# A change to a kernel

A Trainium2 kernel in raw Bass. Each change is traced through the code before it is run; then its result is given, and at the end why.

## The inputs

From the reference program:

~~~python
kernel_name = 'mk_gps_d2_gnn_r16_b4cb25'
~~~

The reference program's inputs, by name, type and shape:

~~~text
x: float32 [6250, 256]
src: int32 [106250]
dst: int32 [106250]
L0_gnn_W: float32 [256, 8, 32]
L0_gnn_att_src: float32 [8, 32]
L0_gnn_att_dst: float32 [8, 32]
L0_gnn_bias: float32 [256]
L0_mix_Wqkv: float32 [768, 256]
L0_mix_ln1_g: float32 [256]
L0_mix_ln1_b: float32 [256]
L0_mix_W1: float32 [256, 256]
L0_mix_b1: float32 [256]
L0_mix_W2: float32 [256, 256]
L0_mix_b2: float32 [256]
L0_mix_ln2_g: float32 [256]
L0_mix_ln2_b: float32 [256]
L0_ffn_router_w: float32 [8, 256]
L0_ffn_w1: float32 [8, 256, 256]
L0_ffn_b1: float32 [8, 256]
L0_ffn_w2: float32 [8, 256, 256]
L0_ffn_b2: float32 [8, 256]
L1_gnn_W1: float32 [4, 64, 256]
L1_gnn_a1: float32 [4, 128]
L1_gnn_W2: float32 [256, 256]
L1_gnn_a2: float32 [512]
L1_mix_W_qkv: float32 [256, 768]
L1_mix_b_qkv: float32 [768]
L1_mix_W_out: float32 [256, 256]
L1_mix_b_out: float32 [256]
L1_ffn_W1: float32 [256, 1024]
L1_ffn_b1: float32 [1024]
L1_ffn_Wg: float32 [1024, 8]
L1_ffn_bg: float32 [8]
L1_ffn_Wd: float32 [8, 1024, 256]
L1_ffn_bd: float32 [8, 256]
~~~

## The kernel

This version passes the check below. Parts that the changes do not touch are left out, as marked.

~~~python
from contextlib import ExitStack
import numpy as np
import concourse.bass as bass
from concourse import mybir
F32 = mybir.dt.float32
I32 = mybir.dt.int32
U32 = mybir.dt.uint32
BF16 = mybir.dt.bfloat16
ALU = mybir.AluOpType
ACT = mybir.ActivationFunctionType
AX = mybir.AxisListType
N = 6250
NB = 49
NP = NB * 128
LAST = N - 48 * 128
E = 106250
NT = 832
NS = NT + 48
NSP = 896
NW = 37
BIG = 1e30
ENGINES = ("sync", "scalar", "vector", "tensor", "gpsimd")
class Queues:
    def __init__(self, nc, ctx):
        self.nc, self.ctx = nc, ctx
        self.q = {e: [] for e in ENGINES}
        self.n_sems = 0
        self.sem = {}
        self.count = {}
        self.dmas = []
        self.phase("p")
    def new_sem(self, name):
        self.n_sems += 1
        return self.ctx.enter_context(self.nc.semaphore(f"{name}_{self.n_sems}"))
    def phase(self, name, engines=ENGINES):
        for e in engines:
            self.sem[e] = self.new_sem(f"{name}_{e}")
            self.count[e] = 0
    def op(self, eng, fns, *waits):
        if not isinstance(fns, (list, tuple)):
            fns = [fns]
        self.count[eng] += 1
        self.q[eng].append(([w for w in waits if w], fns, self.sem[eng], 1))
        return (self.sem[eng], self.count[eng])
    def free(self, eng, fn):
        self.q[eng].append(([], [fn], None, 0))
    def last(self, eng):
        return (self.sem[eng], self.count[eng]) if self.count[eng] else None
    def dma(self, eng, slot, fn, *waits):
        slot.n += 16
        self.q[eng].append(([w for w in waits if w], [fn], slot.sem, 16))
        return (slot.sem, slot.n)
    def barrier(self, name, *slots, pool=True):
        engines = ENGINES if pool else ENGINES[:-1]
        marks = [self.last(e) for e in engines] + [(s.sem, s.n) for s in slots if s.n]
        for e in engines:
            self.q[e].append(([m for m in marks if m], [], None, 0))
        self.phase(name, engines)
    def play(self, eng, e):
        seen = {}
        for waits, fns, sem, inc in self.q[eng]:
            for s, v in waits:
                if seen.get(id(s), 0) < v:
                    e.wait_ge(s, v)
                    seen[id(s)] = v
            for f in fns:
                r = f(e)
            if inc:
                r.then_inc(sem, inc)
class Slot:
    def __init__(self, Q, name):
        self.sem, self.n = Q.new_sem(name), 0
class Ring:
    def __init__(self, aps):
        self.aps, self.i = aps, 0
        self.freed = [() for _ in aps]
    def get(self):
        k = self.i % len(self.aps)
        self.i += 1
        assert self.freed[k] is not None, "a buffer is still in use"
        w, self.freed[k] = self.freed[k], None
        return k, self.aps[k], w
    def free(self, k, *tokens):
        self.freed[k] = tokens
def pipeline(gens):
    gens, live = list(gens), []
    while gens or live:
        if gens:
            live.append(gens.pop(0))
        for g in list(live):
            try:
                next(g)
            except StopIteration:
                live.remove(g)
class Arena:
    def __init__(self, t, size):
        self.t, self.size, self.at = t, size, 0
    def reset(self, at=0):
        self.at = at
    def take(self, *shape, dt=F32):
        n = int(np.prod(shape))
        words = n if dt in (F32, I32, U32) else (n + 1) // 2
        words += words % 2
        assert self.at + words <= self.size, (self.at, words, self.size)
        v = self.t[:, self.at:self.at + words]
        self.at += words
        if dt != F32:
            v = v.bitcast(dt)
        v = v[:, 0:n]
        if len(shape) == 2:
            v = v.rearrange("p (a b) -> p a b", b=shape[1])
        elif len(shape) == 3:
            v = v.rearrange("p (a b c) -> p a b c", b=shape[1], c=shape[2])
        return v
def program(nc, A, out, debug=None):
    ctx = ExitStack()
    with ctx:
        def sb(name, shape, dt=F32):
            return ctx.enter_context(nc.sbuf_tensor(name, shape, dt))
        Q = Queues(nc, ctx)
        op, dma = Q.op, Q.dma
        X = sb("X", [128, NB, 256])
        ART = sb("AR", [128, 33500])
        AR = Arena(ART, 33500)
        ident = sb("ident", [128, 128])
        iota_n = sb("iota_n", [128, 128])
        iota8 = sb("iota8", [128, 8])
        ones = sb("ones", [128, 8])
        hmask = sb("hmask", [128, 132])
        eps = sb("eps", [128, 1])
        REL = sb("REL", [128, NSP])
        SRCI = sb("SRCI", [128, NSP], I32)
        HI = sb("HI", [128, NSP])
        WORDS = sb("WORDS", [1, NW], I32)
        iota_p = sb("iota_p", [128, 1])
        ADS = sb("ADS", [128, NB * 8])
        ASS = sb("ASS", [128, NB])
        FAX = sb("FAX", [128, 392])
        rows4 = sb("rows4", [1, 4, 128])
        MV = sb("MV", [128, NB, 2])
        RS = sb("RS", [128, NB])
        BN = sb("BN", [128, 8, 6])
        banks = [ctx.enter_context(nc.psum_tensor(f"ps{i}", [128, 512], F32)) for i in range(8)]
        def scratch(name, shape, dt=F32):
            return nc.dram_tensor(name, shape, dt, kind="Internal").ap()
        D_se = scratch("D_se", (NT, 128), I32)
        D_de = scratch("D_de", (NT, 128), I32)
        D_b = scratch("D_b", (7, 128), I32)
        D_rel = scratch("D_rel", (NSP, 128))
        D_lo = scratch("D_lo", (NSP, 128))
        D_key = scratch("D_key", (NSP * 128 + 2, 1))
        D_h = scratch("D_h", (NP, 256))
        D_as8 = scratch("D_as8", (NP, 8))
        D_z = scratch("D_z", (NP, 256))
        D_as4 = scratch("D_as4", (NP, 4))
        D_z2 = scratch("D_z2", (NP, 256))
        slots = [Slot(Q, f"d{i}") for i in range(12)]
        wslots = [Slot(Q, f"w{i}") for i in range(4)]
        D_xt = scratch("D_xt", (NP, 260))
        D_idx = scratch("D_idx", (NP, 1), I32)
        oslot8 = [Slot(Q, f"o{i}") for i in range(8)]
        ARK = sb("ARK", [128, 256])
        O0 = sb("O0", [128, NB])
        gslots = [Slot(Q, f"g{i}") for i in range(12)]
        def copy_act(o, i):
            return lambda e: e.activation(o, i, ACT.Copy)
        def tt(o, a, b, f):
            return lambda e: e.tensor_tensor(o, a, b, f)
        def ts(o, a, s1, s2, f1, f2=None):
            if f2 is None:
                return lambda e: e.tensor_scalar(o, a, s1, None, f1)
            return lambda e: e.tensor_scalar(o, a, s1, s2, f1, f2)
        def stt(o, a, s, b, f1, f2):
            return lambda e: e.scalar_tensor_tensor(out=o, in0=a, scalar=s, in1=b, op0=f1, op1=f2)
        def rcp(o, i):
            return lambda e: e.reciprocal(o, i)
        def top8(o, i):
            return lambda e: e.max(o, i)
        def top8_at(o, v, i):
            return lambda e: e.max_index(o, v, i)
        def gelu(o, i, b):
            return lambda e: e.activation(o, i, ACT.Gelu, bias=b)
        def cp(o, i):
            return lambda e: e.tensor_copy(o, i)
        def mm(o, l, r, start=True, stop=True):
            return lambda e: e.matmul(o, l, r, start=start, stop=stop)
        def tr(o, i, k=128):
            return lambda e: e.transpose(o, i, ident[0:k, 0:k])
        def chain(*fns):
            t = None
            for f in fns:
                t = op("vector", f, Q.last("vector"))
            return t
        class Loader:
            def __init__(self):
                self.toks = []
            def load(self, o, i):
                s = slots[len(self.toks) % len(slots)]
                self.toks.append(dma("sync", s, lambda e: e.dma_start(o, i), (s.sem, s.n) if s.n else None))
                return self.toks[-1]
        L = Loader()
        w_edge = [dma("sync", slots[0], lambda e: e.dma_start(D_se.rearrange("t e -> (t e)")[0:E].rearrange("(a b) -> a b", a=10), A["src"].rearrange("(a b) -> a b", a=10))),
                  dma("sync", slots[1], lambda e: e.dma_start(D_de.rearrange("t e -> (t e)")[0:E].rearrange("(a b) -> a b", a=10), A["dst"].rearrange("(a b) -> a b", a=10)))]
        m0 = op("vector", lambda e: e.memset(X[:, NB - 1, :], 0.0))
        wx = [dma("sync", slots[2], lambda e: e.dma_start(X[:, 0:48, :], A["x"][0:6144, :].rearrange("(b p) f -> p b f", p=128))),
              dma("sync", slots[3], lambda e: e.dma_start(X[0:LAST, 48, :], A["x"][6144:N, :]), m0)]
        AR.reset()
        padi = AR.take(2, 246, dt=I32)
        sval = AR.take(7)
        gi = AR.take(NT, dt=I32)
        gf = AR.take(NT)
        it = AR.take(NT)
# ... lines 213 to 216 left out
        tsi = AR.take(7, dt=I32)
        bsf = AR.take(7)
        bsi = AR.take(7, dt=I32)
        b128 = AR.take(7)
        guard = AR.take(2)
        seven = AR.take(8)
        di = AR.take(7, 128, dt=I32)
        si = AR.take(7, 128, dt=I32)
        df = AR.take(7, 128)
        sf = AR.take(7, 128)
        rel = AR.take(7, 128)
        key = AR.take(7, 128)
        vm = AR.take(7, 128)
        hi_, lo_ = AR.take(7, 128, dt=I32), AR.take(7, 128, dt=I32)
        hf, lf = AR.take(7, 128), AR.take(7, 128)
        bi, bf, dl, pw, wf = AR.take(NSP + 2, dt=I32), AR.take(NSP + 2), AR.take(NW * 24), AR.take(NW * 24), AR.take(NW)
        c1 = op("gpsimd", [lambda e: e.memset(ident[:, :], 0.0), lambda e: e.memset(padi[:, 0, :], 0),
                           lambda e: e.memset(padi[:, 1, :], NP - 1), lambda e: e.memset(eps[:, :], 1e-5),
                           lambda e: e.memset(ones[:, :], 1.0), lambda e: e.memset(guard[:, :], -7.0),])
        op("vector", lambda e: e.memset(hmask[:, :], 0.0))
        op("vector", [(lambda h: lambda e: e.memset(hmask[32 * h:32 * h + 32, 32 * h:32 * h + 32], 1.0))(h) for h in range(4)]
           + [(lambda h: lambda e: e.memset(hmask[32 * h:32 * h + 32, 128 + h:129 + h], 1.0))(h) for h in range(4)], Q.last("vector"))
        c2 = op("gpsimd", [lambda e: e.affine_select(out=ident[:, :], in_=ident[:, :], compare_op=ALU.not_equal, fill=1.0, base=0, pattern=[[-1, 128]], channel_multiplier=1)]
                + [lambda e: e.iota(iota_n[:, :], pattern=[[1, 128]], base=0, channel_multiplier=0, allow_small_or_imprecise_dtypes=True),
                   lambda e: e.iota(iota_p[:, :], pattern=[[0, 1]], base=0, channel_multiplier=1, allow_small_or_imprecise_dtypes=True),
                   lambda e: e.iota(iota8[:, :], pattern=[[1, 8]], base=0, channel_multiplier=0, allow_small_or_imprecise_dtypes=True),
                   lambda e: e.iota(sval[:, :], pattern=[[128, 7]], base=0, channel_multiplier=1, allow_small_or_imprecise_dtypes=True),
                   lambda e: e.iota(it[:, :], pattern=[[1, NT]], base=0, channel_multiplier=0, allow_small_or_imprecise_dtypes=True)], c1)
        w_edge += [dma("sync", slots[4], lambda e: e.dma_start(D_se.rearrange("t e -> (t e)")[E:NT * 128].unsqueeze(0), padi[0:1, 0, :]), c1),
                   dma("sync", slots[5], lambda e: e.dma_start(D_de.rearrange("t e -> (t e)")[E:NT * 128].unsqueeze(0), padi[0:1, 1, :]), c1),
                   dma("sync", slots[6], lambda e: e.dma_start(D_key[0:1, :], guard[0:1, 0:1]), c1),
                   dma("sync", slots[7], lambda e: e.dma_start(D_key[NSP * 128 + 1:NSP * 128 + 2, :], guard[0:1, 0:1]), c1)]
        wg = dma("sync", slots[8], lambda e: e.dma_start(gi[0:1, :], D_de[:, 127:128].rearrange("t a -> a t")), *w_edge)
        op("vector", lambda e: e.tensor_scalar(gi[0:1, :], gi[0:1, :], 7, None, ALU.logical_shift_right), wg, c2)
# ... lines 251 to 254 left out
        g = op("vector", lambda e: e.memset(orow[:, :], 1.0), g)
        p = op("tensor", [mm(banks[0][:, 0:416], orow[0:1, :], gf[0:1, 0:416]), mm(banks[1][:, 0:416], orow[0:1, :], gf[0:1, 416:832])], g)
        op("vector", [cp(gb[:, 0:416], banks[0][:, 0:416]), cp(gb[:, 416:832], banks[1][:, 0:416])], p)
        for j in range(7):
            chain(ts(gm[:, :], gb[:, :], sval[:, j:j + 1], None, ALU.is_lt),
                  (lambda j: lambda e: e.tensor_reduce(cnt[:, j:j + 1], gm[:, :], AX.X, ALU.add))(j))
        t = chain(ts(tsf[:, :], cnt[:, :], float(NT - 1), None, ALU.min), cp(tsi[:, :], tsf[:, :]),
                  tt(bsf[:, :], sval[:, :], cnt[:, :], ALU.subtract), cp(bsi[:, :], bsf[:, :]),
                  ts(b128[:, :], bsf[:, :], 128.0, None, ALU.mult))
        wb = dma("sync", slots[9], lambda e: e.dma_start(D_b.rearrange("j p -> p j"), bsi[:, :]), t)
        wb = dma("sync", slots[10], lambda e: e.dma_start(bi[0:1, 1:NSP + 1], D_b.rearrange("j p -> (j p)").unsqueeze(0)), wb)
        wp = dma("sync", slots[11], lambda e: e.dma_start(pw[0:1, :], A["pow2"].unsqueeze(0)))
        op("vector", cp(bf[0:1, 1:NSP + 1], bi[0:1, 1:NSP + 1]), wb)
        op("vector", lambda e: e.memset(bf[0:1, 0:1], 0.0))
        op("vector", tt(dl[0:1, :], bf[0:1, 1:NW * 24 + 1], bf[0:1, 0:NW * 24], ALU.subtract), Q.last("vector"), wp)
        chain(tt(dl[0:1, :], dl[0:1, :], pw[0:1, :], ALU.mult),
              lambda e: e.tensor_reduce(wf[0:1, :], dl[0:1, :].rearrange("p (w i) -> p w i", i=24), AX.X, ALU.add),
              cp(WORDS[0:1, :], wf[0:1, :]))
        for j in range(7):
            a = dma("gpsimd", gslots[0], (lambda j: lambda e: e.indirect_dma_start(
                out=di[:, j, :], out_offset=None, in_=D_de, in_offset=bass.IndirectOffsetOnAxis(ap=tsi[:, j:j + 1], axis=0)))(j), t, (gslots[0].sem, gslots[0].n), *w_edge)
            b = dma("gpsimd", gslots[1], (lambda j: lambda e: e.indirect_dma_start(
                out=si[:, j, :], out_offset=None, in_=D_se, in_offset=bass.IndirectOffsetOnAxis(ap=tsi[:, j:j + 1], axis=0)))(j), t, (gslots[1].sem, gslots[1].n))
            op("vector", cp(df[:, j, :], di[:, j, :]), a)
            u = chain(ts(rel[:, j, :], df[:, j, :], b128[:, j:j + 1], None, ALU.subtract))
            v = op("vector", cp(sf[:, j, :], si[:, j, :]), b)
            op("vector", ts(hi_[:, j, :], si[:, j, :], 7, None, ALU.logical_shift_right))
            op("vector", ts(lo_[:, j, :], si[:, j, :], 127, None, ALU.bitwise_and))
            op("vector", [cp(hf[:, j, :], hi_[:, j, :]), cp(lf[:, j, :], lo_[:, j, :])], Q.last("vector"))
            k = chain(ts(vm[:, j, :], rel[:, j, :], -0.5, None, ALU.is_gt),
                      stt(vm[:, j, :], rel[:, j, :], 127.5, vm[:, j, :], ALU.is_lt, ALU.mult),
                      stt(key[:, j, :], df[:, j, :], 1.0, vm[:, j, :], ALU.add, ALU.mult),
                      ts(key[:, j, :], key[:, j, :], -1.0, None, ALU.add))
            dma("sync", slots[0], (lambda j: lambda e: e.dma_start(
                D_key[1 + j * 16384:1 + (j + 1) * 16384, :].rearrange("(s e) a -> s (e a)", e=128), key[:, j, :]))(j), k, (slots[0].sem, slots[0].n))
            for q, D_t, T in ((2, D_rel, rel), (3, D_lo, lf)):
                dma("sync", slots[q], (lambda D_t, T, j: lambda e: e.dma_start(D_t[128 * j:128 * j + 128, :], T[:, j, :]))(D_t, T, j), k, (slots[q].sem, slots[q].n))
            c = slice(128 * j, 128 * j + 128)
            pe = op("tensor", [tr(banks[2][:, 0:128], rel[:, j, :]), tr(banks[2][:, 128:256], sf[:, j, :]), tr(banks[2][:, 256:384], hf[:, j, :])], k, v)
            op("vector", [cp(REL[:, c], banks[2][:, 0:128]), cp(SRCI[:, c], banks[2][:, 128:256]), cp(HI[:, c], banks[2][:, 256:384])], pe)
        for b in range(NB):
            op("vector", (lambda b: lambda e: e.bn_stats(BN[:, b % 8, :], X[:, b, :]))(b), wx[0] if b < 48 else wx[1], wx[1], Q.last("vector"))
            op("vector", (lambda b: lambda e: e.bn_aggr(MV[:, b, :], BN[:, b % 8, :]))(b), Q.last("vector"))
        Q.barrier("t0", *slots, *gslots)
        def stats():
            for b in range(NB):
                op("vector", (lambda b: lambda e: e.bn_stats(BN[:, b % 8, :], X[:, b, :]))(b), Q.last("vector"))
                op("vector", (lambda b: lambda e: e.bn_aggr(MV[:, b, :], BN[:, b % 8, :]))(b), Q.last("vector"))
        def rstd():
            a = op("scalar", lambda e: e.activation(RS[:, :], MV[:, :, 1], ACT.Sqrt, bias=eps[:, 0:1]), Q.last("vector"))
            return op("vector", lambda e: e.reciprocal(RS[:, :], RS[:, :]), a)
        def ring(n, *shape):
            return Ring([AR.take(*shape) for _ in range(n)])
        def xn_of(o, b):
            return ts(o, X[:, b, :], MV[:, b, 0:1], RS[:, b:b + 1], ALU.subtract, ALU.mult)
        def transposed(src_of, dstT, r_x, r_ps, *w):
            toks = [None] * NB
            def one(b):
                k, xt, fw = r_x.get()
                v = op("vector", src_of(b, xt), *fw, *w)
                yield
                kp, ps, fp = r_ps.get()
                pe = op("tensor", [tr(ps[:, 0:128], xt[:, 0:128]), tr(ps[:, 128:256], xt[:, 128:256])], v, *fp)
                r_x.free(k, pe)
                yield
                a = op("scalar", copy_act(dstT[:, :, 128 * b:128 * b + 128], ps[:, 0:256].rearrange("p (k t) -> p k t", k=2)), pe)
                r_ps.free(kp, a)
                toks[b] = a
            pipeline(one(b) for b in range(NB))
            return toks
        def att_columns(WA, base, W_view, a_src, a_dst, H, L):
            D = 256 // H
            tmp = AR.take(256)
            wb = AR.take(2, 256)
            t = [L.load(wb[:, 0, :], a_src.partition_broadcast(128)), L.load(wb[:, 1, :], a_dst.partition_broadcast(128))]
            r = None
            for k in range(2):
                for n in range(2):
                    op("vector", tt(tmp[:, :], W_view[:, k, 0:256], wb[:, n, :], ALU.mult), *L.toks, Q.last("vector"))
                    r = chain((lambda k, n: lambda e: e.tensor_reduce(WA[:, k, base + n * H:base + (n + 1) * H], tmp[:, :].rearrange("p (h d) -> p h d", h=H), AX.X, ALU.add))(k, n))
            return r
        def tables(XT, toks, WA, H, D_row, D_as, ADS, r_o, r_ps, wslots, *w):
            def one(b):
                kp, ps, fp = r_ps.get()
                pe = op("tensor", [mm(ps[:, 0:256 + 2 * H], XT[:, k, 128 * b:128 * b + 128], WA[:, k, 0:256 + 2 * H], k == 0, k == 1) for k in range(2)], toks[b], *w, *fp)
                yield
                ko, o, fo = r_o.get()
                a = op("scalar", [copy_act(o[:, 0:256 + H], ps[:, 0:256 + H]), copy_act(ADS[:, b * H:b * H + H], ps[:, 256 + H:256 + 2 * H])], pe, *fo)
                r_ps.free(kp, a)
                yield
                s = wslots[b % len(wslots)]
                rows = slice(128 * b, 128 * b + 128)
                t = [dma("sync", s, lambda e: e.dma_start(D_row[rows, :], o[:, 0:256]), a),
                     dma("sync", s, lambda e: e.dma_start(D_as[rows, :], o[:, 256:256 + H]), a)]
                r_o.free(ko, t[-1])
            pipeline(one(b) for b in range(NB))
        def ln_tile(src, dst, g, bb, sm, *w):
            op("vector", lambda e: e.bn_stats(sm[:, 0:6], src), *w, Q.last("vector"))
            v = chain(lambda e: e.bn_aggr(sm[:, 6:8], sm[:, 0:6]))
            yield v
            a = op("scalar", lambda e: e.activation(sm[:, 8:9], sm[:, 7:8], ACT.Sqrt, bias=eps[:, 0:1]), v)
            yield a
            op("vector", lambda e: e.reciprocal(sm[:, 9:10], sm[:, 8:9]), a)
            v = chain(ts(dst, src, sm[:, 6:7], sm[:, 9:10], ALU.subtract, ALU.mult),
                      tt(dst, dst, g, ALU.mult), tt(dst, dst, bb, ALU.add))
            yield v
        regs = {}
        def block_of(e, name, s, scale, words=None, most=48):
            words = WORDS if words is None else words
            if name not in regs:
                regs[name] = [e.alloc_register(f"{name}_{r}") for r in ("at", "word", "bit")]
            at_, word, bit = regs[name]
            if s == 0:
                e.reg_mov(at_, 0)
            if s % 24 == 0:
                e.reg_load(word, words[0:1, s // 24:s // 24 + 1])
            e.reg_alu(bit, word, 1, ALU.bitwise_and)
            e.reg_alu(word, word, 1, ALU.logical_shift_right)
            e.reg_mul(bit, bit, scale)
            e.reg_add(at_, at_, bit)
            return e.snap(at_, min_val=0, max_val=most * scale)
        EDGE = ART[:, 26332:33500]
        def place(H, C, J, s):
            return EDGE[:, (s % J * C + s // J) * H:(s % J * C + s // J + 1) * H]
        def gather_scores(H, C, J, D_as):
            for s in range(NSP):
                g = gslots[s % 12]
                dma("gpsimd", g, (lambda s: lambda e: e.indirect_dma_start(
                    out=place(H, C, J, s), out_offset=None, in_=D_as,
                    in_offset=bass.IndirectOffsetOnAxis(ap=SRCI[:, s:s + 1], axis=0)))(s))
            return [(g.sem, g.n) for g in gslots]
        def onehots(D_t, r_b, r_t, slot0, use):
            def one(q):
                kb, rb, fb = r_b.get()
                sl = slots[slot0 + q % len(r_b.aps)]
                w = dma("sync", sl, lambda e: e.dma_start(rb, D_t[8 * q:8 * q + 8, :].rearrange("s e -> (s e)").partition_broadcast(128)), *fb, (sl.sem, sl.n))
                yield
                kt, st, ft = r_t.get()
                v = op("vector", ts(st, rb, iota_p[:, 0:1], None, ALU.is_equal), w, *ft)
                r_b.free(kb, v)
                yield
                for i in range(8):
                    pe = use(8 * q + i, st[:, 128 * i:128 * i + 128], v)
                r_t.free(kt, pe)
            pipeline(one(q) for q in range(NSP // 8))
        def gnn(H, C, J, slope, D_row, name, gathered):
            W = J * 128
            assert C * H == 128 and C * J == NSP
            YW = 256 + H
            CH = 448 // (J * H)
            AR.reset()
            SC = AR.take(7168)
            ADV = SC[:, 0:NSP * H] if H > 1 else SC[:, 1024:1024 + NSP]
            B2 = AR.take(7170)
            at_ = AR.at
            r_b, r_t = ring(4, 1024), ring(2, 1024)
            AR.reset(at_)
            FA = AR.take(7168, dt=BF16)
            FB = AR.take(7168, dt=BF16)
            SC, B2w, FA, FB = SC[:, 0:W], B2[:, 0:W], FA[:, 0:W], FB[:, 0:W]
            B1 = EDGE[:, 0:W]
            E1 = EDGE[:, 0:NSP * H]
            sm = AR.take(8)
            row = rows4
            ad_by_chunk = ADV.rearrange("p (j c h) -> p c j h", j=J, h=H)
            by_chunk = E1.rearrange("p (j c h) -> p c j h", j=J, h=H)
            KW = B2[:, 0:W + 2]
            win = bass.AP(D_key.tensor, D_key.offset, [[W, C], [0, H], [1, W + 2]])
            wk = dma("sync", slots[8], lambda e: e.dma_start(KW, win))
            ASV = None
            if H == 1:
                ASV = SC
                mk = FAX
                r_p = Ring(banks[2:6])
                box = {}
                def use(s, st, v):
                    if s % 8 == 0:
                        box["k"], box["ps"], box["w"] = r_p.get()
                    ps = box["ps"]
                    pe = op("tensor", mm(ps[:, 49 * (s % 8):49 * (s % 8) + 49], st, ASS[:, :]), v, *box["w"])
                    if s % 8 == 7:
                        op("vector", tt(mk[:, :].rearrange("p (s b) -> p s b", b=49), iota_n[:, 0:49].unsqueeze(1).to_broadcast([128, 8, 49]),
                                        HI[:, s - 7:s + 1].unsqueeze(2).to_broadcast([128, 8, 49]), ALU.is_equal), Q.last("vector"))
                        op("vector", tt(mk[:, :], mk[:, :], ps[:, 0:392], ALU.mult), pe, Q.last("vector"))
                        v = chain((lambda s: lambda e: e.tensor_reduce(ASV[:, s - 7:s + 1], mk[:, :].rearrange("p (s b) -> p s b", b=49), AX.X, ALU.add))(s))
                        r_p.free(box["k"], v)
                    return pe
                onehots(D_lo, r_b, r_t, 0, use)
            r_p = Ring(banks[0:2])
            acc_ = {}
            def use2(s, st, v):
                i = s % (448 // H)
                if i == 0:
                    acc_["k"], acc_["ps"], acc_["w"] = r_p.get()
                ps = acc_["ps"]
                box = []
                if s < NS:
                    Q.free("tensor", lambda e: box.append(block_of(e, "pe", s, H)))
                def f(e):
                    if s < NS:
                        return e.matmul(ps[:, H * i:H * i + H], st, ADS[:, bass.ds(box[0], H)], start=True, stop=True)
                    return e.matmul(ps[:, H * i:H * i + H], st, ADS[:, 48 * H:49 * H], start=True, stop=True)
                pe = op("tensor", f, v, *acc_["w"])
                if i == 448 // H - 1:
                    c0 = s // (448 // H) * CH
                    a_ = op("scalar", copy_act(ad_by_chunk[:, c0:c0 + CH, :, :], ps[:, 0:448].rearrange("p (c j h) -> p c j h", j=J, h=H)), pe)
                    r_p.free(acc_["k"], a_)
                return pe
            onehots(D_rel, r_b, r_t, 4, use2)
            if H == 1:
                v = op("vector", tt(by_chunk[:, :, :, 0], ad_by_chunk[:, :, :, 0], ASV[:, 0:NSP].rearrange("p (c j) -> p c j", j=J), ALU.add), Q.last("scalar"), Q.last("vector"))
            else:
                v = op("vector", tt(E1, E1, ADV, ALU.add), *gathered, Q.last("scalar"))
            v = chain(stt(E1, E1, slope, E1, ALU.mult, ALU.max))
            rp = Ring(banks[0:6])
            for j0 in range(0, J, 4):
                nj = min(4, J - j0)
                kp, ps, fp = rp.get()
                pe = op("tensor", [tr(ps[:, 128 * i:128 * i + 128], E1[:, 128 * (j0 + i):128 * (j0 + i) + 128]) for i in range(nj)], v, *fp)
                a = op("scalar", copy_act(SC[:, 128 * j0:128 * (j0 + nj)], ps[:, 0:128 * nj]), pe)
                rp.free(kp, a)
            op("vector", tt(FA, KW[:, 1:W + 1], KW[:, 0:W], ALU.is_equal), wk, v, Q.last("tensor"))
            v = op("vector", tt(FB, KW[:, 1:W + 1], KW[:, 2:W + 2], ALU.is_equal))
            for F in (FA, FB):
                op("vector", ts(F, F, -1.0, BIG, ALU.add, ALU.mult), v)
            def segscan(o, x, F, rev):
                d = (lambda ap: ap[:, ::-1]) if rev else (lambda ap: ap)
                end = 0 if rev else W - 1
                scan = lambda init: (lambda e: e.tensor_tensor_scan(d(o), d(F), d(x), init, ALU.add, ALU.max))
                v = chain(lambda e: e.tensor_reduce(sm[:, 1:2], F, AX.X, ALU.min))
                op("vector", scan(-BIG), v, Q.last("scalar"))
                v = chain(cp(sm[:, 0:1], o[:, end:end + 1]))
                pe = op("tensor", [tr(banks[7][0:1, 0:128], sm[:, 0:1]), tr(banks[7][0:1, 128:256], sm[:, 1:2])], v)
                r = lambda i: row[0:1, i, :]
                op("vector", [cp(r(0).rearrange("p (h c) -> p h c", h=H), banks[7][0:1, 0:128].rearrange("p (c h) -> p h c", h=H)),
                              cp(r(1).rearrange("p (h c) -> p h c", h=H), banks[7][0:1, 128:256].rearrange("p (c h) -> p h c", h=H)),
                              lambda e: e.memset(r(3), -BIG)], pe)
                hc = r(2).rearrange("p (h c) -> p h c", h=H)
                ch = r(3).rearrange("p (c h) -> p h c", h=H)
                v = chain(lambda e: e.tensor_tensor_scan(d(r(2)), d(r(1)), d(r(0)), -BIG, ALU.add, ALU.max),
                          cp(ch[:, :, 0:C - 1], hc[:, :, 1:C]) if rev else cp(ch[:, :, 1:C], hc[:, :, 0:C - 1]))
                pe = op("tensor", mm(banks[7][:, 256:257], row[0:1, 3, :], ones[0:1, 0:1]), v)
                op("vector", cp(sm[:, 2:3], banks[7][:, 256:257]), pe)
                return chain(scan(sm[:, 2:3]))
            segscan(B1, SC, FA, False)
            segscan(B2w, B1, FB, True)
            v = chain(tt(SC, SC, B2w, ALU.subtract))
            a = op("scalar", lambda e: e.activation(SC, SC, ACT.Exp), v)
            for j0 in range(0, J, 4):
                nj = min(4, J - j0)
                kp, ps, fp = rp.get()
                pe = op("tensor", [tr(ps[:, 128 * i:128 * i + 128], SC[:, 128 * (j0 + i):128 * (j0 + i) + 128]) for i in range(nj)], a, *fp)
                a2 = op("scalar", copy_act(E1[:, 128 * j0:128 * (j0 + nj)], ps[:, 0:128 * nj]), pe)
                rp.free(kp, a2)
            Q.barrier(name + "b", *slots, *gslots)
            AR.reset()
            Yf = AR.take(NB * YW)
            G = ring(10, 256)
            M = ring(4, 256)
            S = ring(4, 128)
            rp = Ring(banks[0:8])
            state = {"y": op("vector", lambda e: e.memset(Yf, 0.0))}
            def step(s):
                kg, gt, fg = G.get()
                sl = gslots[s % 10]
                gk = dma("gpsimd", sl, lambda e: e.indirect_dma_start(
                    out=gt[:, :], out_offset=None, in_=D_row,
                    in_offset=bass.IndirectOffsetOnAxis(ap=SRCI[:, s:s + 1], axis=0)), *fg)
                for _ in range(6):
                    yield
                kS, st, fS = S.get()
                ee = place(H, C, J, s)
                if H == 1:
                    w = v = op("vector", ts(st[:, :], iota_n[:, :], REL[:, s:s + 1], ee, ALU.is_equal, ALU.mult), *fS)
                    mt, w, sums = gt, gk, ones[:, 0:1]
                else:
                    kM, mt, fM = M.get()
                    op("vector", ts(st[:, :], iota_n[:, :], REL[:, s:s + 1], None, ALU.is_equal), *fS)
                    w = v = op("vector", tt(mt[:, :].rearrange("p (h d) -> p h d", h=H), gt[:, :].rearrange("p (h d) -> p h d", h=H),
                                            ee.unsqueeze(2).to_broadcast([128, H, 256 // H]), ALU.mult), gk, *fM)
                    G.free(kg, v)
                    sums = ee
                kp, ps, fp = rp.get()
                pe = op("tensor", [mm(ps[:, 0:256], st[:, :], mt[:, :]), mm(ps[:, 256:YW], st[:, :], sums)], v, w, *fp)
                S.free(kS, pe)
                if H == 1:
                    G.free(kg, pe)
                else:
                    M.free(kM, pe)
                for _ in range(4):
                    yield
                box = []
                Q.free("vector", lambda e: box.append(block_of(e, "dve", s, YW)))
                def add(e):
                    o = Yf[:, bass.ds(box[0], YW)]
                    return e.tensor_tensor(o, ps[:, 0:YW], o, ALU.add)
                v = op("vector", add, pe, state["y"])
                state["y"] = v
                rp.free(kp, v)
            pipeline(step(s) for s in range(NS))
            Y = Yf.rearrange("p (b n) -> p b n", b=NB)
            den = AR.take(NB, H)
            v = chain(ts(den[:, :, :], Y[:, :, 256:YW], 1e-16, None, ALU.add), rcp(den[:, :, :], den[:, :, :]))
            for b in range(NB):
                v2 = op("vector", tt(Y[:, b, 0:256].rearrange("p (h d) -> p h d", h=H), Y[:, b, 0:256].rearrange("p (h d) -> p h d", h=H),
                                     den[:, b, :].unsqueeze(2).to_broadcast([128, H, 256 // H]), ALU.mult), v)
            Q.barrier(name + "c", *gslots)
            return Y[:, :, 0:256]
        rstd()
        AR.reset()
        XT = AR.take(2, NP)
        WA = AR.take(2, 272)
# ... lines 567 to 571 left out
        KVB = AR.take(2, 132)
        L = Loader()
# ... lines 574 to 579 left out
        L.load(b1c[:, :], A["L0_mix_b1"].rearrange("(k p) -> p k", p=128))
        mark = AR.at
        wa = att_columns(WA, 256, WA, A["ga_s0"], A["ga_d0"], 8, L)
        rp = Ring(banks[0:4])
        toks = transposed(lambda b, o: xn_of(o, b), XT, ring(3, 256), rp, Q.last("vector"))
        tables(XT, toks, WA, 8, D_h, D_as8, ADS, ring(4, 272), rp, wslots, wa)
        Q.barrier("mix0a", *slots, *wslots)
        gathered = gather_scores(8, 16, 56, D_as8)
        AR.reset(mark)
        rk, rv, re = ring(4, 256), ring(4, 2, 130), ring(4, 256)
        m1 = op("vector", [(lambda r: lambda e: e.memset(r[:, :, 128:130], 1.0))(r) for r in rv.aps])
        rp = Ring(banks[0:4])
        acc = []
        def kv_tile(b):
            K = 128 if b < 48 else LAST
            kp, ps, fp = rp.get()
            pe = op("tensor", [mm(ps[:, 0:512], XT[:, k, 128 * b:128 * b + 128], Wkv[:, k, 256:768], k == 0, k == 1) for k in range(2)], *fp)
            yield
            ke, e_, fe = re.get()
            kk, kt, fk = rk.get()
            kv, vt, fv = rv.get()
            v = op("vector", ts(e_[:, :], ps[:, 0:256], 0.0, None, ALU.min), pe, *fe)
            a2 = op("scalar", copy_act(vt[:, :, 0:128], ps[:, 256:512].rearrange("p (j n) -> p j n", j=2)), v, *fv, m1)
            a = op("scalar", lambda e: e.activation(e_[:, :], e_[:, :], ACT.Exp), v)
            yield
            v = op("vector", stt(kt[:, :], ps[:, 0:256], 0.0, e_[:, :], ALU.max, ALU.add), a, *fk)
            rp.free(kp, v, a2)
            re.free(ke, v)
# ... lines 608 to 627 left out
        rp = Ring(banks[0:8])
# ... lines 629 to 709 left out
        Y = gnn(8, 16, 56, 0.2, D_h, "g0", gathered)
        AR.reset(NB * 264)
        bg = AR.take(256)
        L = Loader()
# ... lines 714 to 724 left out
        RW = AR.take(2, 8)
# ... lines 726 to 728 left out
        XT = AR.take(2, NP)
        OUT = AR.take(4, 256)
        L = Loader()
# ... lines 732 to 735 left out
        rp = Ring(banks[0:8])
        toks = transposed(lambda b, o: xn_of(o, b), XT, rx, rp, Q.last("vector"))
        sm = ring(4, 64)
        COMB = AR.take(NB, 8)
# ... lines 740 to 742 left out
        def softmax8(ps, s_, pe, *w):
            v = op("vector", lambda e: e.tensor_reduce(s_[:, 8:9], ps, AX.X, ALU.max), pe, *w)
            v = chain(ts(s_[:, 9:10], s_[:, 8:9], -1.0, None, ALU.mult))
            a = op("scalar", lambda e: e.activation(s_[:, 0:8], ps, ACT.Exp, bias=s_[:, 9:10], accum_out=s_[:, 10:11]), v)
            op("vector", lambda e: e.reciprocal(s_[:, 11:12], s_[:, 10:11]), a)
            return chain(ts(s_[:, 0:8], s_[:, 0:8], s_[:, 11:12], None, ALU.mult)), a
# ... lines 749 to 768 left out
        rp = Ring(banks[0:8])
# ... lines 770 to 788 left out
        rp = Ring(banks[0:8])
# ... lines 790 to 822 left out
        XT = AR.take(2, NP)
        WA = AR.take(2, 264)
# ... lines 825 to 828 left out
        L = Loader()
# ... lines 830 to 834 left out
        KV = AR.take(2, 256)
        mark = AR.at
        wa = att_columns(WA, 256, WA, A["ga_s1"], A["ga_d1"], 4, L)
        rp = Ring(banks[0:4])
        toks = transposed(lambda b, o: xn_of(o, b), XT, ring(3, 256), rp, Q.last("vector"))
        tables(XT, toks, WA, 4, D_z, D_as4, ADS, ring(4, 264), rp, wslots, wa)
        Q.barrier("mix1a", *slots, *wslots)
        gathered = gather_scores(4, 32, 28, D_as4)
        AR.reset(mark)
        rp = Ring(banks[0:4])
# ... lines 845 to 847 left out
        def centered_square(kv, sq, sm, v, b):
            v = op("vector", lambda e: e.tensor_reduce(sm[:, 0:1], kv[:, 0:256], AX.X, ALU.add), v)
            v = chain(ts(sm[:, 0:1], sm[:, 0:1], -1.0 / 256, None, ALU.mult))
            a = op("scalar", lambda e: e.activation(sq[:, 0:256], kv[:, 0:256], ACT.Square, bias=sm[:, 0:1], accum_out=sm[:, 1:2]), v)
            op("vector", ts(sm[:, 2:3], sm[:, 1:2], 1e-7, None, ALU.add), a)
            return chain(lambda e: e.reciprocal(sm[:, 3:4], sm[:, 2:3]), ts(sq[:, 0:256], sq[:, 0:256], sm[:, 3:4], None, ALU.mult))
        def kv1(b):
            K = 128 if b < 48 else LAST
# ... lines 856 to 881 left out
        rp = Ring(banks[0:8])
# ... lines 883 to 933 left out
        Y = gnn(4, 32, 28, 0.01, D_z, "g1", gathered)
        AR.reset(NB * 260)
        WA = AR.take(2, 258)
        L = Loader()
# ... lines 938 to 943 left out
        rp = Ring(banks[0:8])
# ... lines 945 to 973 left out
        Y = gnn(1, 128, 7, 0.01, D_z2, "g2", ())
# ... lines 975 to 983 left out
        NE = NB + 7
        NG = NE // 4
# ... lines 986 to 991 left out
        L = Loader()
# ... lines 993 to 996 left out
        LD = [dma("sync", wslots[0], lambda e: e.dma_start(bd[0:1, :], A["L1_ffn_bd"].rearrange("e n -> (e n)").unsqueeze(0)), (wslots[0].sem, wslots[0].n))]
# ... lines 998 to 1008 left out
        rp = Ring(banks[0:8])
# ... lines 1010 to 1060 left out
        O, PF, BS = AR.take(NB, 8), AR.take(NB, 8), AR.take(8, NB)
        CUM, TE = AR.take(8 * NB), AR.take(8, NB)
# ... lines 1063 to 1072 left out
        IDG = AR.take(NE, dt=I32)
        assert AR.at <= 33500
        wpw = dma("sync", slots[0], lambda e: e.dma_start(pw1[0:1, :], A["pow2"][0:72].unsqueeze(0)), (slots[0].sem, slots[0].n))
        IT = dict(allow_small_or_imprecise_dtypes=True)
# ... lines 1077 to 1080 left out
        EI = aux[:, :, 3]
# ... lines 1082 to 1101 left out
        END = CUM[:, :].rearrange("p (e b) -> p e b", b=NB)[:, 0:7, NB - 1]
# ... lines 1103 to 1134 left out
        XA = Arena(X[:, :, :].rearrange("p b f -> p (b f)"), NB * 256)
# ... lines 1136 to 1143 left out
        rp = Ring(banks[0:8])
        oslots = []
        def ffn1(q):
# ... lines 1147 to 1173 left out
            for i in range(4):
# ... lines 1175 to 1178 left out
                kp, ps, fp = rp.get()
                def bias_mm(e, ps=ps, box=box):
                    return e.matmul(ps[:, 0:256], orow1[0:1, :], bd[0:1, bass.ds(box[0], 256)], start=True, stop=False)
                def e_mm(m, i=i, ps=ps, box=box):
                    return lambda e: e.matmul(ps[:, 0:256], h[:, m, 128 * i:128 * i + 128], Wd[:, m, bass.ds(box[0], 256)], start=False, stop=(m == 7))
                pe = op("tensor", [bias_mm] + [e_mm(m) for m in range(8)], a2, vo, *fp)
# ... lines 1185 to 1212 left out
    def _(e):
        Q.play("sync", e)
    @block.scalar
    def _(e):
        Q.play("scalar", e)
    @block.vector
    def _(e):
        Q.play("vector", e)
    @block.tensor
    def _(e):
        Q.play("tensor", e)
    @block.gpsimd
    def _(e):
        Q.play("gpsimd", e)
def kernel(debug=None, **inputs):
# ... lines 1228 to 1251 left out
    for k, v in arrays.items():
        v = _np.ascontiguousarray(v)
        fed[f"in_{k}"] = v
        args[k] = nc.dram_tensor(f"in_{k}", v.shape, _mybir.dt.from_np(v.dtype), kind="ExternalInput").ap()
    out = nc.dram_tensor("out_0", (N, 256), _mybir.dt.float32, kind="ExternalOutput").ap()
# ... lines 1257 to 1260 left out
~~~

## The check

Each version is built for the chip and then run in the instruction-level simulator with its race detector on. The run must end, and the outputs must be finite and agree with the reference within bounds. A version can fail by a data race, a semaphore race, a deadlock, NaN or inf, wrong values, a read of memory that it has not written, or a refusal by the build. The simulator fills memory that was never written with NaN and refuses most reads of bytes that still belong to an earlier tile.

## Change 1, to the kernel above

~~~diff
--- before.py
+++ after.py
@@ -135,6 +135,8 @@
         iota_p = sb("iota_p", [128, 1])
         ADS = sb("ADS", [128, NB * 8])
         ASS = sb("ASS", [128, NB])
+        AD3 = [sb(f"AD3_{i}", [128, NB * 8], BF16) for i in range(3)]
+        AS3 = [sb(f"AS3_{i}", [128, NB], BF16) for i in range(3)]
         FAX = sb("FAX", [128, 392])
         rows4 = sb("rows4", [1, 4, 128])
         MV = sb("MV", [128, NB, 2])
@@ -146,8 +148,8 @@
         D_se = scratch("D_se", (NT, 128), I32)
         D_de = scratch("D_de", (NT, 128), I32)
         D_b = scratch("D_b", (7, 128), I32)
-        D_rel = scratch("D_rel", (NSP, 128))
-        D_lo = scratch("D_lo", (NSP, 128))
+        D_rel = scratch("D_rel", (NSP, 128), BF16)
+        D_lo = scratch("D_lo", (NSP, 128), BF16)
         D_key = scratch("D_key", (NSP * 128 + 2, 1))
         D_h = scratch("D_h", (NP, 256))
         D_as8 = scratch("D_as8", (NP, 8))
@@ -229,6 +231,7 @@
         vm = AR.take(7, 128)
         hi_, lo_ = AR.take(7, 128, dt=I32), AR.take(7, 128, dt=I32)
         hf, lf = AR.take(7, 128), AR.take(7, 128)
+        relb, lob = AR.take(7, 128, dt=BF16), AR.take(7, 128, dt=BF16)
         bi, bf, dl, pw, wf = AR.take(NSP + 2, dt=I32), AR.take(NSP + 2), AR.take(NW * 24), AR.take(NW * 24), AR.take(NW)
         c1 = op("gpsimd", [lambda e: e.memset(ident[:, :], 0.0), lambda e: e.memset(padi[:, 0, :], 0),
                            lambda e: e.memset(padi[:, 1, :], NP - 1), lambda e: e.memset(eps[:, :], 1e-5),
@@ -287,7 +290,8 @@
                       ts(key[:, j, :], key[:, j, :], -1.0, None, ALU.add))
             dma("sync", slots[0], (lambda j: lambda e: e.dma_start(
                 D_key[1 + j * 16384:1 + (j + 1) * 16384, :].rearrange("(s e) a -> s (e a)", e=128), key[:, j, :]))(j), k, (slots[0].sem, slots[0].n))
-            for q, D_t, T in ((2, D_rel, rel), (3, D_lo, lf)):
+            k = op("vector", [cp(relb[:, j, :], rel[:, j, :]), cp(lob[:, j, :], lf[:, j, :])], k)
+            for q, D_t, T in ((2, D_rel, relb), (3, D_lo, lob)):
                 dma("sync", slots[q], (lambda D_t, T, j: lambda e: e.dma_start(D_t[128 * j:128 * j + 128, :], T[:, j, :]))(D_t, T, j), k, (slots[q].sem, slots[q].n))
             c = slice(128 * j, 128 * j + 128)
             pe = op("tensor", [tr(banks[2][:, 0:128], rel[:, j, :]), tr(banks[2][:, 128:256], sf[:, j, :]), tr(banks[2][:, 256:384], hf[:, j, :])], k, v)
@@ -374,15 +378,22 @@
             e.reg_add(at_, at_, bit)
             return e.snap(at_, min_val=0, max_val=most * scale)
         EDGE = ART[:, 26332:33500]
+        def split3(x, parts, tmp, *w):
+            v = op("vector", cp(parts[0], x), *w)
+            v = chain(tt(tmp, x, parts[0], ALU.subtract), cp(parts[1], tmp), tt(tmp, tmp, parts[1], ALU.subtract), cp(parts[2], tmp))
+            return v
         def place(H, C, J, s):
             return EDGE[:, (s % J * C + s // J) * H:(s % J * C + s // J + 1) * H]
         def gather_scores(H, C, J, D_as):
-            for s in range(NSP):
-                g = gslots[s % 12]
-                dma("gpsimd", g, (lambda s: lambda e: e.indirect_dma_start(
+            toks = []
+            for n in range(NSP):
+                s = n % C * J + n // C
+                g = gslots[n % 12]
+                t = dma("gpsimd", g, (lambda s: lambda e: e.indirect_dma_start(
                     out=place(H, C, J, s), out_offset=None, in_=D_as,
                     in_offset=bass.IndirectOffsetOnAxis(ap=SRCI[:, s:s + 1], axis=0)))(s))
-            return [(g.sem, g.n) for g in gslots]
+                toks.append(t)
+            return toks
         def onehots(D_t, r_b, r_t, slot0, use):
             def one(q):
                 kb, rb, fb = r_b.get()
@@ -404,13 +415,12 @@
             CH = 448 // (J * H)
             AR.reset()
             SC = AR.take(7168)
+            B2 = AR.take(7170)
             ADV = SC[:, 0:NSP * H] if H > 1 else SC[:, 1024:1024 + NSP]
-            B2 = AR.take(7170)
-            at_ = AR.at
-            r_b, r_t = ring(4, 1024), ring(2, 1024)
-            AR.reset(at_)
             FA = AR.take(7168, dt=BF16)
             FB = AR.take(7168, dt=BF16)
+            r_b = Ring([AR.take(1024, dt=BF16) for _ in range(5)])
+            r_t = Ring([AR.take(1024, dt=BF16) for _ in range(4)])
             SC, B2w, FA, FB = SC[:, 0:W], B2[:, 0:W], FA[:, 0:W], FB[:, 0:W]
             B1 = EDGE[:, 0:W]
             E1 = EDGE[:, 0:NSP * H]
@@ -420,7 +430,14 @@
             by_chunk = E1.rearrange("p (j c h) -> p c j h", j=J, h=H)
             KW = B2[:, 0:W + 2]
             win = bass.AP(D_key.tensor, D_key.offset, [[W, C], [0, H], [1, W + 2]])
-            wk = dma("sync", slots[8], lambda e: e.dma_start(KW, win))
+            wk = dma("sync", slots[10], lambda e: e.dma_start(KW, win))
+            split3(ADS[:, 0:NB * H], [t[:, 0:NB * H] for t in AD3], SC[:, 0:NB * H])
+            if H == 1:
+                split3(ASS[:, :], [t[:, :] for t in AS3], SC[:, 0:NB], Q.last("vector"))
+            op("vector", tt(FA, KW[:, 1:W + 1], KW[:, 0:W], ALU.is_equal), wk)
+            v = op("vector", tt(FB, KW[:, 1:W + 1], KW[:, 2:W + 2], ALU.is_equal))
+            for F in (FA, FB):
+                op("vector", ts(F, F, -1.0, BIG, ALU.add, ALU.mult), v)
             ASV = None
             if H == 1:
                 ASV = SC
@@ -431,7 +448,7 @@
                     if s % 8 == 0:
                         box["k"], box["ps"], box["w"] = r_p.get()
                     ps = box["ps"]
-                    pe = op("tensor", mm(ps[:, 49 * (s % 8):49 * (s % 8) + 49], st, ASS[:, :]), v, *box["w"])
+                    pe = op("tensor", [mm(ps[:, 49 * (s % 8):49 * (s % 8) + 49], st, AS3[n][:, :], n == 0, n == 2) for n in range(3)], v, *box["w"])
                     if s % 8 == 7:
                         op("vector", tt(mk[:, :].rearrange("p (s b) -> p s b", b=49), iota_n[:, 0:49].unsqueeze(1).to_broadcast([128, 8, 49]),
                                         HI[:, s - 7:s + 1].unsqueeze(2).to_broadcast([128, 8, 49]), ALU.is_equal), Q.last("vector"))
@@ -450,33 +467,30 @@
                 box = []
                 if s < NS:
                     Q.free("tensor", lambda e: box.append(block_of(e, "pe", s, H)))
-                def f(e):
-                    if s < NS:
-                        return e.matmul(ps[:, H * i:H * i + H], st, ADS[:, bass.ds(box[0], H)], start=True, stop=True)
-                    return e.matmul(ps[:, H * i:H * i + H], st, ADS[:, 48 * H:49 * H], start=True, stop=True)
-                pe = op("tensor", f, v, *acc_["w"])
+                def f(n):
+                    return lambda e: e.matmul(ps[:, H * i:H * i + H], st, AD3[n][:, bass.ds(box[0], H)] if s < NS else AD3[n][:, 48 * H:49 * H],
+                                              start=n == 0, stop=n == 2)
+                pe = op("tensor", [f(0), f(1), f(2)], v, *acc_["w"])
                 if i == 448 // H - 1:
                     c0 = s // (448 // H) * CH
                     a_ = op("scalar", copy_act(ad_by_chunk[:, c0:c0 + CH, :, :], ps[:, 0:448].rearrange("p (c j h) -> p c j h", j=J, h=H)), pe)
                     r_p.free(acc_["k"], a_)
                 return pe
-            onehots(D_rel, r_b, r_t, 4, use2)
+            onehots(D_rel, r_b, r_t, 5, use2)
             if H == 1:
                 v = op("vector", tt(by_chunk[:, :, :, 0], ad_by_chunk[:, :, :, 0], ASV[:, 0:NSP].rearrange("p (c j) -> p c j", j=J), ALU.add), Q.last("scalar"), Q.last("vector"))
-            else:
-                v = op("vector", tt(E1, E1, ADV, ALU.add), *gathered, Q.last("scalar"))
-            v = chain(stt(E1, E1, slope, E1, ALU.mult, ALU.max))
-            rp = Ring(banks[0:6])
+            rp = Ring(banks[2:6])
+            ad_done = Q.last("scalar")
             for j0 in range(0, J, 4):
                 nj = min(4, J - j0)
+                c = slice(128 * j0, 128 * (j0 + nj))
+                if H > 1:
+                    v = op("vector", tt(E1[:, c], E1[:, c], ADV[:, c], ALU.add), ad_done, *gathered[(j0 + nj) * C - 12:(j0 + nj) * C])
+                v = op("vector", stt(E1[:, c], E1[:, c], slope, E1[:, c], ALU.mult, ALU.max), v)
                 kp, ps, fp = rp.get()
                 pe = op("tensor", [tr(ps[:, 128 * i:128 * i + 128], E1[:, 128 * (j0 + i):128 * (j0 + i) + 128]) for i in range(nj)], v, *fp)
-                a = op("scalar", copy_act(SC[:, 128 * j0:128 * (j0 + nj)], ps[:, 0:128 * nj]), pe)
+                a = op("scalar", copy_act(SC[:, c], ps[:, 0:128 * nj]), pe, v)
                 rp.free(kp, a)
-            op("vector", tt(FA, KW[:, 1:W + 1], KW[:, 0:W], ALU.is_equal), wk, v, Q.last("tensor"))
-            v = op("vector", tt(FB, KW[:, 1:W + 1], KW[:, 2:W + 2], ALU.is_equal))
-            for F in (FA, FB):
-                op("vector", ts(F, F, -1.0, BIG, ALU.add, ALU.mult), v)
             def segscan(o, x, F, rev):
                 d = (lambda ap: ap[:, ::-1]) if rev else (lambda ap: ap)
                 end = 0 if rev else W - 1
~~~

### Trace

1. Hunks in order.
- New SBUF tensors AD3 (3 × [128,392] bf16) and AS3 (3 × [128,49] bf16).
- D_rel and D_lo become bf16 in DRAM.
- Arena tiles `relb`, `lob` are added, with a vector op converting into them; `k` is rebound.
- `split3` is added. `gather_scores` issues in a new order and returns 896 tokens on the 12 gslots.
- The `gnn` arena is reordered: r_b is 5 and r_t is 4 bf16 tiles placed after FA/FB. `wk` moves to slots[10], and the flag computation moves up.
- `use` and `use2` issue three accumulating matmuls. D_rel loads use slots 5..9.
- The score loop is chunked, uses banks 2..5, and waits on slices of `gathered`.

2. Space. X and AR take 50176 + 134000 = 184176 bytes. The other printed tensors bring this to about 204080. AD3 adds 2352 and AS3 adds 294, giving about 206.7 KB against the about 208 KiB that the Trainium skill's SBUF page gives as usable. It fits.
Arena in `gnn`: 7168 + 7170 + 3584 + 3584 = 21506. Five r_b of 512 words give 24066, four r_t give 26114, and sm gives 26122. EDGE starts at 26332, so no ring reaches the gather destination.

3. Does bf16 damage the indices? `lo` is 0..127 and exact. Valid `rel` is 0..127 and exact. An invalid rel of at least 128 rounds to something at least 128, and a negative integer stays at or below -1. The compare with `iota_p` keeps its answer. `cp(relb), cp(lob)` waits for old `k`. The DMAs wait for the new `k`, whose increment sits on the second copy of the in-order vector queue. The DMA types match on both sides, so the HWDGE queue makes no cast.

4. split3. `cp(parts[0], x)` reads ADS, which scalar wrote in `tables` before barrier mix0a (g0) or mix1a (g1). Each later step is chained. The sum of three bf16 parts carries about 24 bits. The temporary is SC[:, 0:NB*H]. Scalar later writes ADV over it, but only after `pe`, which waits for a one-hot `v` later in the vector queue than split3. For H=1 the second split3 waits for `Q.last("vector")`, and the ASV reductions are chained after it.

5. Flags. `wk` fills KW; the FA compare waits for `wk`; the FB compare follows; both `ts` wait for `v`. The removed wait on `Q.last("tensor")` protected rings that aliased FA/FB. Those rings now lie at 21506 and above, so the wait is no longer needed. B2w is overwritten only in the second segscan, after chained vector work. Whether slots[10] is quiet at entry depends on left-out lines.

6. One-hots. r_b has 5 buffers with slots `slot0 + q % 5`: D_lo on 0..4, D_rel on 5..9, `wk` on 10. Each load waits for its own slot's earlier count. q=0 on slot 5, q=5 on slot 5 after 16, and q=111 on slot 6 show no overlap. Four r_t buffers are freed by the last `pe` of eight. The operands `st` and AD3[n] are both bf16 and PSUM is fp32, which is legal.

7. Matmul groups. For s: n=0 has start, n=1 and n=2 add, n=2 stops. Groups in a bank are issued one after another. A new start clears the bank's bits but not its data, as the skill's PSUM page states, so finished columns survive. `Q.free` runs block_of once, before the three closures read `box[0]`. The largest offset is 48H, ending at 49H ≤ 392.

8. Score banks. `Ring(banks[2:6])` starts with no waits. For H=1 these banks were read by vector before the op whose token is `v`, and `pe` waits for `v`. `a` writes SC[:, c] over ADV[:, c] after `pe` and `v`, and `v` is the stt behind the tt that read it. B1 aliases E1, and the first scan waits for `Q.last("scalar")`, which follows every transpose. These accesses close.

9. Gather order. With n, s = n % C * J + n // C, so s % J = n // C and s // J = n % C. `place` gives column block n. Chunk j0=0 of g0 reads columns 0..511, which are gathers 0..63. A middle chunk j0=28 needs n < 512; the last needs n < 896. The arithmetic of the slice is right: twelve consecutive n cover each gslot once.

10. Are those tokens safe to wait on? The issue is `dma("gpsimd", g, ...)` with no waits at all, so gathers n and n+12 can be in flight together on one semaphore. The old return value was `[(g.sem, g.n) for g in gslots]`, the final total, which only all completions can reach. The new first chunk waits for `gathered[52:64]`. Gather 52 is the fifth on slot 4 (4, 16, 28, 40, 52), so for a history count b its token is b+80. Gather 64 is on slot 4 too and adds 16 more, and nothing makes it wait for the vector wait or for gather 52.

11. What meets b+80? The skill's DMA page says 16 engines each post +1, and that with two DMAs sharing a semaphore the early completions of a later one can fill the count before the earlier has fully landed. It also says nothing orders DMAs across the 16 engines. Increments from gather 64 can therefore stand in for missing ones of gather 52, and the vector tt could read EDGE columns still being written. The same holds in the middle chunk and in g1 (first slice 116:128). Only the last slice, 884:896, holds final totals.

12. Could something order it anyway? No barrier with gslots is printed between `gather_scores` and `gnn`. The tokens are carried into `gnn` to be waited there, and `barrier` has a `pool=False` form that leaves gpsimd out. Left-out lines may hold a barrier, but the printed lines show none. Elsewhere an intermediate gslot token is paired with a self-wait: the prologue gathers on gslots[0] and gslots[1] pass `(gslots[0].sem, gslots[0].n)` and its counterpart. In `step`, reuse of gslots[s % 10] goes through `*fg`, whose token follows a wait on `gk`. The new waits have neither.

13. Weighing. Arithmetic, space, operand legality and PSUM use hold. The remaining fault is the intermediate wait on gslots with later gathers in flight, met first in g0 at j0=0. It should be reported as a semaphore race; the unordered EDGE access would be its consequence. The doubt is whether the detector treats gathers of one gpsimd queue as completing in order. The forecast is a semaphore race.

Verdict before the run: it fails with a semaphore race (chance of passing: 32 in 100).

### Result

The version failed with a semaphore race.

~~~text
SemaphoreRace: DVE (I-9519) waits for semaphore $133 g4_34 >= 80, which can be met by Pool (I-126598) (incremented it to 16), Pool (I-126634) (incremented it to 32), Pool (I-126670) (incremented it to 48), Pool (I-126706) (incremented it to 64), Pool (I-126742) (incremented it to 80) and also by Pool (I-126598) (incremented it to 16), Pool (I-126634) (incremented it to 32), Pool (I-126670) (incremented it to 48), Pool (I-126706) (incremented it to 64), Pool (I-126742) (incremented it to 80), Pool (I-126778) (incremented it to 96), Pool (I-126814) (incremented it to 112), Pool (I-126850) (incremented it to 128), Pool (I-126886) (incremented it to 144), Pool (I-126922) (incremented it to 160), Pool (I-126958) (incremented it to 176), Pool (I-126994) (incremented it to 192), Pool (I-127030) (incremented it to 208), Pool (I-127066) (incremented it to 224), Pool (I-127102) (incremented it to 
~~~

## Trying a fix

Steps 10 and 11 found this: `g4_34` is slot 4, DVE I-9519's 80 is `gathered[52]`, counting gathers 4, 16, 28, 40 and 52 (16 to 80); Pool I-126778, to 96, is gather 64. The message is cut later. Each gather must await its slot's previous count.

~~~diff
--- before.py
+++ after.py
@@ -392,5 +392,5 @@
                 t = dma("gpsimd", g, (lambda s: lambda e: e.indirect_dma_start(
                     out=place(H, C, J, s), out_offset=None, in_=D_as,
-                    in_offset=bass.IndirectOffsetOnAxis(ap=SRCI[:, s:s + 1], axis=0)))(s))
+                    in_offset=bass.IndirectOffsetOnAxis(ap=SRCI[:, s:s + 1], axis=0)))(s), (g.sem, g.n))
                 toks.append(t)
             return toks
~~~

Gather n+12 is now issued only after gather n's full count, so its increments follow every increment that the wait for 80 counted. Twelve tokens then cover all earlier gathers in both g0 and g1. The pair is evaluated before `slot.n` grows, so no gather waits for itself. Memory is unchanged. The remaining risk is a hidden second fault, such as slots[10] at entry or the accumulating bf16 matmuls. Chance of passing: 83 in 100.

The patched version passed the check.

The run bears out that the fault was the missing order between gathers n and n+12 of one slot. Waiting for gather n's count is one way to give it; issuing the later gathers after the vector wait would be another. The patched version was not run on a chip. The patch cures the fault and keeps the new gather order, the chunked waits and the bf16 matmuls. It gives up overlap between gathers on one slot, so at most twelve are in flight.

## Why change 1 failed

The rule is on the Trainium skill's DMA page: with two DMAs in flight on one semaphore, early completions of the later can fill the count before the earlier has landed. Before the change the gathers were unchained too, but each slot's final total was awaited, which needs every completion. A chip could be harmed too: the add could read scores that have not landed. How often is not run.

The trace in hindsight. The forecast was right, by the right cause. Steps 10 and 11 decided it, with step 9 supplying the slice.

Step 8 is false for g2: "writes SC[:, c] over ADV[:, c]". With H=1, `ADV` is `SC[:, 1024:1024 + NSP]` and c ends at 896, so it overwrites `ASV`. Step 4's "Scalar later writes ADV over it" is false there for the same reason. Neither opens a hazard.

Step 13's doubt is settled: the detector does not take gathers of one Pool queue as completing in order. The result also shows that no hidden barrier of step 12 protected the wait. Step 5 left `slots[10]` open, because it rests on left-out lines; the patched version keeps that code and passes.

To carry over. When a wait on a DMA semaphore asks for less than the final total, check that each later DMA on that semaphore is issued either after that wait or after all the increments that the wait counts.
